# A change to a kernel

A Trainium2 kernel in Tile for eight cores. Each change is traced through the code before it is run; then its result is given, and at the end why.

## The inputs

From the reference program:

~~~python
kernel_name = 'mk_seq_preln_d1_jaxref_r4_7b0c52'
~~~

The reference program's inputs, by name, type and shape, before any split over the cores:

~~~text
L0_attn_x: bfloat16 [2, 2048, 256]
L0_attn_Wq: bfloat16 [256, 256]
L0_attn_Wk: bfloat16 [256, 256]
L0_attn_Wv: bfloat16 [256, 256]
L0_attn_Wb: bfloat16 [256, 4]
L0_attn_conv_q: bfloat16 [256, 1, 4]
L0_attn_conv_k: bfloat16 [256, 1, 4]
L0_attn_conv_v: bfloat16 [256, 1, 4]
L0_attn_g: bfloat16 [64]
L0_attn_Wo: bfloat16 [256, 256]
L0_ffn_centroids: bfloat16 [8, 256]
L0_ffn_routing_bias: bfloat16 [8]
L0_ffn_Wfc_r: bfloat16 [8, 1024, 256]
L0_ffn_Wproj_r: bfloat16 [8, 256, 1024]
L0_ffn_Wfc_sh: bfloat16 [2, 1024, 256]
L0_ffn_Wproj_sh: bfloat16 [2, 256, 1024]
~~~

## The kernel

This version passes the check below. Parts that the changes do not touch are left out, as marked.

~~~python
import numpy as np
import ml_dtypes
import concourse.bass as bass
from concourse import mybir
from concourse.libnrt import PhysicalAddress
from concourse.replica_groups import get_dma_mask_from_physical, logical_to_physical_core_id
AF = mybir.ActivationFunctionType
ALU = mybir.AluOpType
AX = mybir.AxisListType
BF = mybir.dt.bfloat16
F32 = mybir.dt.float32
GROUPS = [list(range(8))]
def input_shard_spec():
    c8 = ("core_a", "core_b", "hbm")
    return {
        "L0_attn_x": ("core_a", ("core_b", "hbm"), None),
        "L0_ffn_Wfc_r": (c8, None, None),
        "L0_ffn_Wproj_r": (c8, None, None),
        "L0_ffn_Wfc_sh": ("core_a", ("core_b", "hbm"), None),
        "L0_ffn_Wproj_sh": ("core_a", None, ("core_b", "hbm")),
    }
def _consts():
    i = np.arange(128)
    I, J = i[:, None], i[None, :]
# ... lines 25 to 40 left out
    c["iota1"] = np.tile(np.arange(1, 65), (128, 1))
    c["iota65"] = np.tile(np.arange(65, 129), (128, 1))
    c["io8"] = np.tile(np.arange(8), (128, 4))
# ... lines 44 to 46 left out
    c["pini"] = np.tile(np.repeat([1.0, 0.0], 16)[None, :], (128, 1))
# ... lines 48 to 71 left out
def kernel(tc, ins, outs):
# ... lines 73 to 80 left out
    ):
        _n = [0]
        TAGS = {"ksq": "s1", "Ysb": "s1", "xn": "s2", "Pk": "s2", "diag": "s3", "lr0": "s3", "qkvT": "s4", "lr1": "s4"}
        KEEP = ("x", "pc", "cst", "idt", "xf", "xfb", "xfT", "cent", "rb", "mv2", "rs2", "s_pj", "ob", "acc", "g_sh", "g_fc0", "g_fc1", "g_pj0", "g_pj1")
        at_cm = tc.sbuf_pool(name="at", bufs=1)
        at = at_cm.__enter__()
        def T(shape, dt=BF, name="t"):
            _n[0] += 1
            return (sb if name in KEEP else at).tile(shape, dt, name=f"{name}_{_n[0]}", tag=TAGS.get(name, f"{name}_{_n[0]}"))
        def P(shape, dt=F32):
            _n[0] += 1
            return pp.tile(shape, dt, name=f"ps_{_n[0]}", tag="b")
        def H(shape, dt=F32):
            _n[0] += 1
            return pp.tile(shape, dt, name=f"ph_{_n[0]}", tag="b")
        E = mybir.EngineType
# ... lines 97 to 104 left out
        z0 = T([128, 1], F32, "z0")
        nc.gpsimd.memset(z0[:], 0.0)
        x_sb = T([128, 4, 256], BF, "x")
# ... lines 108 to 121 left out
        def ld_cw(i, q):
            q.dma_start(out=cw_b[:, i], in_=ins["L0_attn_conv_" + "qkv"[i]][:, :, :].rearrange("(k p) o j -> p k (o j)", p=128))
        def ld_w(i, q):
            q.dma_start(out=wqkv[:, i], in_=ins["L0_attn_W" + "qkv"[i]][:, :].rearrange("(k p) c -> p k c", p=128))
# ... lines 126 to 128 left out
        for hf in range(2):
# ... lines 130 to 137 left out
        def late_loads():
            nc.sync.dma_start(out=fs_n[:], in_=ins["L0_ffn_Wfc_sh"][0].rearrange("(t p) d -> p t d", p=128))
            nc.sync.dma_start(out=ps_n[:], in_=ins["L0_ffn_Wproj_sh"][0].rearrange("(t p) f -> p t f", p=128))
            nc.sync.dma_start(out=fr_n[:], in_=ins["L0_ffn_Wfc_r"][0].rearrange("(t p) d -> p t d", p=128))
            nc.sync.dma_start(out=cst[:, 128:], in_=cdram[:, 128:])
            for h in range(2):
                nc.sync.dma_start(out=g_b[64 * h:64 * h + 64, :], in_=ins["L0_attn_g"][:].unsqueeze(1))
            nc.sync.dma_start(out=wo_b[:], in_=ins["L0_attn_Wo"][:, :].rearrange("(k p) c -> p k c", p=128))
            nc.sync.dma_start(out=cent[:], in_=ins["L0_ffn_centroids"][:, :])
            nc.sync.dma_start(out=rb_b[:], in_=ins["L0_ffn_routing_bias"][:].partition_broadcast(128))
            nc.sync.dma_start(out=pr_n[:], in_=ins["L0_ffn_Wproj_r"][0].rearrange("(t p) f -> p t f", p=128))
        def C(k):
            o, w = coff[k]
            return cst[:, o:o + w]
        ident = idt[:]
        nc.scalar.preload_act_table_set("abs_reciprocal_sqrt_and_small")
        def warm(n, dep=None):
            wps = P([128, 512])
            for i in range(n):
                nc.tensor.matmul(wps[:], wsrc[:, 0:128], wsrc[:], start=True, stop=True)
        warm(12)
        def cp(eng, out, in_):
            if eng is nc.scalar:
                eng.copy(out, in_)
            else:
                eng.tensor_copy(out, in_)
        I32 = mybir.dt.int32
        def rsqrt(out, xin, n, np_=128, iters=2):
# ... lines 166 to 169 left out
            V = nc.vector
# ... lines 171 to 178 left out
        def diag_pool(i, ct):
            n = len(ct)
            nc.gpsimd.tensor_tensor(diag[:, i, ct[0]:ct[-1] + 1].rearrange("p a b c -> p (a b) c"),
                                    ident.unsqueeze(1).to_broadcast([128, 4 * n, 128]),
                                    cw_b[:, i, ct[0]:ct[-1] + 1].rearrange("p a b -> p (a b)").unsqueeze(2).to_broadcast([128, 4 * n, 128]),
                                    ALU.mult)
# ... lines 185 to 193 left out
        def xnT_t(t, eng):
            for k in range(2):
                nc.tensor.transpose(pts[t][:, k], xn[:, t, k * 128:k * 128 + 128], ident)
            cp(eng, xnT[:, :, 4 + 128 * t:132 + 128 * t], pts[t][:])
        for hf in range(2):
# ... lines 199 to 222 left out
        def w_sh(eng):
            pt = P([128, 2, 256], BF)
            for k in range(2):
                for f in range(2):
                    nc.tensor.transpose(pt[:, k, f * 128:f * 128 + 128], fs_n[:, f, k * 128:k * 128 + 128], ident)
            cp(eng, s_sh[:, 0], pt[:])
            pt = P([128, 2, 256], BF)
            for f in range(2):
                for k in range(2):
                    nc.tensor.transpose(pt[:, f, k * 128:k * 128 + 128], ps_n[:, k, f * 128:f * 128 + 128], ident)
            cp(eng, s_sh[:, 1], pt[:])
        def w_fc(k, eng):
            for h in range(2):
                pt = P([128, 4, 128], BF)
                for f in range(4):
                    nc.tensor.transpose(pt[:, f], fr_n[:, 4 * h + f, k * 128:k * 128 + 128], ident)
                cp(eng, s_fc[:, k, h * 512:h * 512 + 512], pt[:].rearrange("p f c -> p (f c)"))
        def w_pj(h, eng):
            pt = P([128, 2, 256], BF)
            for f in range(2):
                for k in range(2):
                    nc.tensor.transpose(pt[:, f, k * 128:k * 128 + 128], pr_n[:, k, (2 * h + f) * 128:(2 * h + f) * 128 + 128], ident)
            cp(eng, s_pj[:, 2 * h:2 * h + 2], pt[:])
# ... lines 246 to 248 left out
        bc_list = [(g_sh, s_sh[:].rearrange("p a b c -> p (a b c)")),
                   (g_fc[0], s_fc[:, 0]), (g_fc[1], s_fc[:, 1]),
                   (g_pj[0], s_pj[:, 0:4].rearrange("p a b -> p (a b)")),
                   (g_pj[1], s_pj[:, 4:8].rearrange("p a b -> p (a b)"))]
        def gather(dst, src):
            with tc.collective(replica_groups=GROUPS, shared_outs=[dst[:]], sems=1) as cc:
                (recv,) = cc.sems
                inc = cc.remote_dma_broadcast_einops(dst[:], src, remote_sem=recv, repeat="R p f -> S p R f")
                cc.wait_inc(recv, 16, acquire=[dst[:]])
        qkvT = T([128, 3, 2, 516], BF, "qkvT")
        def qkv(i, e0, e1):
            for ct in range(2):
                pq = P([128, 512])
                for k in range(2):
                    nc.tensor.matmul(pq[:], wqkv[:, i, k, ct * 128:ct * 128 + 128], xnT[:, k, 4:516],
                                     start=(k == 0), stop=(k == 1))
                cp(e0 if ct == 0 else e1, qkvT[:, i, ct, 4:516], pq[:])
# ... lines 266 to 269 left out
        qT = T([128, 2, 512], BF, "qT")
# ... lines 271 to 274 left out
        def h64(ap):
            return ap.rearrange("p t (h d) -> p (t h) d", h=4)
        def bc(ap, n):
            return ap.unsqueeze(2).to_broadcast([128, n, 64])
        def conv_mm(pk, i, hf, t2s):
            for t2 in t2s:
                t = 2 * hf + t2
                for ct in range(2):
                    for j in range(4):
                        nc.tensor.matmul(pk[:, t2, ct * 128:ct * 128 + 128],
                                         qkvT[:, i, ct, t * 128 + j + 1:t * 128 + j + 129], diag[:, i, ct, j],
                                         start=(j == 0), stop=(j == 3))
        def conv_act(pk, hf, dst):
            nc.scalar.activation(dst[:, 2 * hf:2 * hf + 2], pk[:], AF.Silu)
        def conv_tok(pk, i, hf, dst, t2s):
            conv_mm(pk, i, hf, t2s)
            conv_act(pk, hf, dst)
        def conv_q(ct, pq, js):
            for j in js:
                nc.tensor.matmul(pq[:], diag[:, 0, ct, j], qkvT[:, 0, ct, j + 1:j + 513], start=(j == 0), stop=(j == 3))
            if js[-1] == 3:
                nc.scalar.activation(qT[:, ct], pq[:], AF.Silu)
        def k_sums(hf):
            s = slice(2 * hf, 2 * hf + 2)
            nc.vector.tensor_tensor(ksq[:, s], kt[:, s], kt[:, s], ALU.mult)
            nc.vector.reduce_sum(kss[:, 8 * hf:8 * hf + 8], h64(ksq[:, s]), axis=AX.X)
# ... lines 301 to 315 left out
        k_sums(0)
        pb = H([128, 4, 4])
        for t in range(4):
            for k in range(2):
                nc.tensor.matmul(pb[:, t], xnT[:, k, 4 + t * 128:4 + t * 128 + 128], wb[:, k], start=(k == 0), stop=(k == 1))
        nc.scalar.activation(beta[:], pb[:].rearrange("p t h -> p (t h)"), AF.Tanh, scale=0.5)
        rsqrt(rk[:], kss[:], 16)
        qkv(0, nc.scalar, nc.scalar)
# ... lines 324 to 328 left out
        rkb = T([128, 16], F32, "rkb")
        nc.gpsimd.tensor_scalar(beta[:], beta[:], 0.5, 0.5, ALU.mult, ALU.add)
        nc.vector.tensor_tensor(rkb[:], rk[:], beta[:], ALU.mult)
        kn = T([128, 4, 256], BF, "kn")
        kb = T([128, 4, 256], BF, "kb")
        vb = T([128, 4, 256], BF, "vb")
        knT = T([128, 2, 512], BF, "knT")
        kbT = T([128, 2, 512], BF, "kbT")
        c0, c1, s0, s1 = slice(0, 8), slice(8, 16), slice(0, 2), slice(2, 4)
        nc.gpsimd.tensor_tensor(h64(kb[:, s0]), h64(kt[:, s0]), bc(rkb[:, c0], 8), ALU.mult)
        nc.vector.tensor_tensor(h64(kn[:, s0]), h64(kt[:, s0]), bc(rk[:, c0], 8), ALU.mult)
        nc.vector.tensor_tensor(h64(kn[:, s1]), h64(kt[:, s1]), bc(rk[:, c1], 8), ALU.mult)
        nc.vector.tensor_tensor(h64(kb[:, s1]), h64(kt[:, s1]), bc(rkb[:, c1], 8), ALU.mult)
        gather(*bc_list[0])
        def H2():
            return H([128, 2, 128])
        def sq(name):
            return [T([128, 2, 128], BF, name + str(s)) for s in range(2)]
        L8, L8T, G, o8T, o16 = sq("L8"), sq("L8T"), sq("G"), sq("o8T"), sq("o16")
        AA = []
        M2 = lambda ap: ap.unsqueeze(1).to_broadcast([128, 2, 128])
        for s, (e1, e2) in enumerate(((nc.scalar, nc.scalar), (nc.scalar, nc.vector))):
            for src, dst, eng in ((kn, knT, e1), (kb, kbT, e2)):
                pt = H([128, 2, 2, 128], BF)
                for t2 in range(2):
                    for ct in range(2):
                        nc.tensor.transpose(pt[:, ct, t2], src[:, 2 * s + t2, ct * 128:ct * 128 + 128], ident)
                cp(eng, dst[:, :, 256 * s:256 * s + 256], pt[:].rearrange("p c t k -> p c (t k)"))
        conv_act(pv1, 1, vt)
        for s in range(2):
            pAT, pA = H2(), H2()
            for t2 in range(2):
                sl = slice(s * 256 + t2 * 128, s * 256 + t2 * 128 + 128)
                for ct in range(2):
                    nc.tensor.matmul(pAT[:, t2], knT[:, ct, sl], kbT[:, ct, sl], start=(ct == 0), stop=(ct == 1))
            for t2 in range(2):
                sl = slice(s * 256 + t2 * 128, s * 256 + t2 * 128 + 128)
                for ct in range(2):
                    nc.tensor.matmul(pA[:, t2], kbT[:, ct, sl], knT[:, ct, sl], start=(ct == 0), stop=(ct == 1))
            nc.vector.tensor_tensor(L8T[s][:], pAT[:], M2(C("nu8")), ALU.mult)
            nc.vector.tensor_tensor(L8[s][:], pA[:], M2(C("nl8")), ALU.mult)
            Ac, ATc = T([128, 2, 128], BF, "Ac%d" % s), T([128, 2, 128], BF, "ATc%d" % s)
            nc.scalar.copy(ATc[:], pAT[:])
            nc.scalar.copy(Ac[:], pA[:])
            AA.append((ATc, Ac))
        conv_q(0, P([128, 512]), range(4))
        for s in range(2):
            nc.gpsimd.tensor_tensor(G[s][:], L8[s][:], M2(ident), ALU.add)
        for s in range(2):
            nc.gpsimd.tensor_tensor(o8T[s][:], AA[s][0][:], M2(C("off8t")), ALU.mult)
        gather(*bc_list[1])
        for s in range(2):
            nc.gpsimd.tensor_tensor(o16[s][:], AA[s][1][:], M2(C("off16")), ALU.mult)
        for s, c8 in ((s0, c0), (s1, c1)):
            nc.gpsimd.tensor_tensor(h64(vb[:, s]), h64(vt[:, s]), bc(beta[:, c8], 8), ALU.mult)
        def mm(out, terms):
            for t in range(2):
                for n, (l, r) in enumerate(terms):
                    lt = l[:, t] if len(l.shape) == 3 else l
                    rt = r[:, t] if len(r.shape) == 3 else r
                    nc.tensor.matmul(out[:, t], lt, rt, start=(n == 0), stop=(n == len(terms) - 1))
        def stage(d1, t1, d2=None, t2=None):
            for s in range(2):
                p1 = H2()
                mm(p1, t1(s))
                if d2 is None:
                    if s == 0:
                        nc.scalar.copy(d1[s][:], p1[:])
                    else:
                        nc.vector.tensor_copy(d1[s][:], p1[:])
                else:
                    nc.scalar.copy(d1[s][:], p1[:])
                    p2 = H2()
                    mm(p2, t2(s))
                    nc.vector.tensor_copy(d2[s][:], p2[:])
        qe = T([128, 2, 512], BF, "qe")
        rq = T([128, 2, 8, 2], F32, "rq")
        P2, P2T = sq("P2"), sq("P2T")
        pq1 = P([128, 512])
        stage(P2, lambda s: [(L8T[s][:], L8[s][:])], P2T, lambda s: [(L8[s][:], L8T[s][:])])
        conv_q(1, pq1, (0,))
        Y, Q4T = sq("Y"), sq("Q4T")
        stage(Q4T, lambda s: [(P2[s][:], P2T[s][:]), (ident, ident)], Y, lambda s: [(P2T[s][:], G[s][:]), (ident, G[s][:])])
        conv_q(1, pq1, (1,))
        X, XT = sq("X8"), sq("X8T")
        stage(X, lambda s: [(Q4T[s][:], Y[s][:])], XT, lambda s: [(Y[s][:], Q4T[s][:])])
        conv_q(1, pq1, (2,))
        g32 = T([128, 1], F32, "g32")
        nc.vector.tensor_copy(g32[:], g_b[:])
        rb = T([128, 8], F32, "rb")
        nc.vector.tensor_copy(rb[:], rb_b[:])
        wo = T([128, 2, 256], BF, "wo")
        nc.vector.tensor_scalar(wo[:], wo_b[:], g32[:, 0:1], None, ALU.mult)
        Pm = sq("Pm")
        stage(Pm, lambda s: [(o8T[s][:], X[s][:])])
        conv_q(1, pq1, (3,))
        D, DT = sq("D"), sq("DT")
        stage(DT, lambda s: [(Pm[s][:], XT[s][:]), (ident, XT[s][:])], D, lambda s: [(XT[s][:], Pm[s][:]), (ident, X[s][:])])
        nc.gpsimd.tensor_tensor(qe[:], qT[:], qT[:], ALU.mult)
        N, NT = sq("N"), sq("NT")
        stage(N, lambda s: [(DT[s][:], o16[s][:])], NT, lambda s: [(o16[s][:], DT[s][:])])
        Q2T, Y2 = sq("Q2T"), sq("Y2")
        stage(Q2T, lambda s: [(N[s][:], NT[s][:]), (ident, ident)], Y2, lambda s: [(NT[s][:], D[s][:]), (ident, D[s][:])])
        Xf = sq("Xf")
        for s in range(2):
            p1 = H2()
            mm(p1, [(Q2T[s][:], Y2[s][:])])
            (nc.scalar.mul(Xf[s][:], p1[:], 3.0) if s == 0 else nc.vector.tensor_scalar(Xf[s][:], p1[:], 3.0, None, ALU.mult))
        Ysb = T([128, 4, 256], BF, "Ysb")
        Pk = T([128, 4, 256], BF, "Pk")
        Pv = T([128, 4, 256], BF, "Pv")
        pco = H([128, 2, 2, 8])
        pys = []
        for t in range(4):
            py = H([128, 256])
            nc.tensor.matmul(py[:], Xf[t // 2][:, t % 2], kn[:, t], start=True, stop=False)
            nc.tensor.matmul(py[:], C("idm2"), kn[:, t], start=False, stop=True)
            pys.append(py)
        for t in range(4):
            nc.scalar.copy(Ysb[:, t], pys[t][:])
            pv_eng = nc.gpsimd if t < 2 else nc.vector
            nc.vector.tensor_tensor(Pk[:, t], Ysb[:, t], kb[:, t], ALU.mult)
            pv_eng.tensor_tensor(Pv[:, t], Ysb[:, t], vb[:, t], ALU.mult)
        tc.keep_in_program_order(nc.scalar.preload_act_table_set("abs_reciprocal_sqrt_and_small"))
        nc.tensor.matmul(pco[:].rearrange("p a c n -> p (a c n)"), C("ones")[0:1], C("pini")[0:1], start=True, stop=False)
        for t in range(4):
            for ab, src in ((0, Pk), (1, Pv)):
                for ct in range(2):
                    nc.tensor.matmul(pco[:, ab, ct, 2 * t:2 * t + 2], src[:, t, ct * 128:ct * 128 + 128],
                                     C("chunk2" if ab else "nchunk2"), start=False, stop=(t == 3 and ab == 1 and ct == 1))
        cAB = T([128, 2, 2, 9], F32, "cAB")
        cA, cB = cAB[:, 0], cAB[:, 1]
        zer = T([128, 8], F32, "zer")
        nc.gpsimd.memset(zer[:], 0.0)
        nc.gpsimd.memset(cA[:, :, 0:1], 1.0)
        nc.gpsimd.memset(cB[:, :, 0:1], 0.0)
        for ct in range(2):
            nc.vector.tensor_tensor_scan(cA[:, ct, 1:9], pco[:, 0, ct], zer[:], 1.0, ALU.mult, ALU.add)
        cb = T([128, 2, 8], F32, "cb")
        nc.vector.tensor_copy(cb[:], pco[:, 1])
        for ct in range(2):
            nc.vector.tensor_tensor_scan(cB[:, ct, 1:9], pco[:, 0, ct], cb[:, ct], 0.0, ALU.mult, ALU.add)
        exd = T([128, 8, 4], F32, "exd")
        with tc.collective(replica_groups=GROUPS, shared_outs=[exd[:]], sems=1) as cc:
# ... lines 473 to 476 left out
        def spec(ap):
            return ap.rearrange("p k (n c) -> p k n c", c=64)[:, :, :, 0:2]
        pqs = H([128, 2, 16])
        for ct in range(2):
            nc.tensor.matmul(pqs[:, ct].rearrange("p (n c) -> p n c", c=2), C("head"),
                             qe[:, ct].rearrange("p (n c) -> p n c", c=64)[:, :, 0:2], start=True, stop=True)
        rqf = rq[:].rearrange("p k n c -> p (k n c)")
        nc.scalar.activation(rqf, pqs[:].rearrange("p k n -> p (k n)"), AF.Abs_reciprocal_sqrt, bias=z0[:, 0:1], scale=1.0)
        pvs = H([128, 2, 16])
        for ct in range(2):
            for t in range(4):
                nc.tensor.matmul(pvs[:, ct, 4 * t:4 * t + 4], vb[:, t, ct * 128:ct * 128 + 128], C("sel4"), start=True, stop=True)
        qn = T([128, 2, 8, 2], F32, "qn")
        nc.vector.tensor_tensor(qn[:], spec(qT[:]), rq[:], ALU.mult)
        sp = T([128, 2, 8, 3], BF, "sp")
        nc.vector.tensor_tensor(sp[:, :, :, 2:3], spec(kbT[:])[:, :, :, 1:2], spec(knT[:])[:, :, :, 0:1], ALU.mult)
        nc.vector.tensor_tensor(sp[:, :, :, 0:2], qn[:], spec(knT[:]), ALU.mult)
        pal = H([128, 24])
        for ct in range(2):
# ... lines 496 to 498 left out
        nc.vector.tensor_copy(wu[:, 1], pvs[:].rearrange("p k (n c) -> p k n c", c=2))
        nc.vector.memset(spec(qe[:]), 1.0 / 64)
        al = T([128, 8, 3], F32, "al")
        nc.vector.tensor_tensor(al[:], pal[:].rearrange("p (n c) -> p n c", c=3), pc[:, 40:43].unsqueeze(1).to_broadcast([128, 8, 3]), ALU.mult)
        w4 = wu[:].rearrange("p i k n c -> p (i k) n c")
        tmp8 = T([128, 4, 8], F32, "tmp8")
        nc.vector.tensor_tensor(tmp8[:], w4[:, :, :, 0], al[:, :, 2].unsqueeze(1).to_broadcast([128, 4, 8]), ALU.mult)
        nc.vector.tensor_tensor(w4[:, :, :, 1], w4[:, :, :, 1], tmp8[:], ALU.add)
        for i in range(2):
            nc.vector.tensor_tensor(wu[:, i], wu[:, i], al[:, :, 0:2].unsqueeze(1).to_broadcast([128, 2, 8, 2]), ALU.mult)
        adds = wu[:, 1]
        nc.vector.tensor_tensor(spec(qT[:]), qn[:], wu[:, 0], ALU.subtract)
        w_fc(1, nc.scalar)
        gather(*bc_list[2])
        w_pj(0, nc.scalar)
        w_pj(1, nc.scalar)
        gather(*bc_list[3])
        w_pj(2, nc.scalar)
        w_pj(3, nc.scalar)
        ev = exd[:].rearrange("p r (a c) -> p a c r", a=2)
        fAB = T([128, 2, 2, 8], F32, "fAB")
        for a in range(2):
            nc.vector.tensor_tensor(fAB[:, a], ev[:, a], pc[:, 16 + 8 * a:24 + 8 * a].unsqueeze(1).to_broadcast([128, 2, 8]), ALU.mult)
        nc.vector.tensor_tensor(fAB[:, 0], fAB[:, 0], pc[:, 32:40].unsqueeze(1).to_broadcast([128, 2, 8]), ALU.add)
        sS = T([128, 2, 8], F32, "sS")
        Sd = T([128, 2, 8], F32, "Sd")
        nc.vector.tensor_tensor_scan(sS[:].rearrange("p c r -> p (c r)"), fAB[:, 0].rearrange("p c r -> p (c r)"),
                                     fAB[:, 1].rearrange("p c r -> p (c r)"), 0.0, ALU.mult, ALU.add)
        for ct in range(2):
            nc.vector.scalar_tensor_tensor(Sd[:, ct], cA[:, ct, 0:8], sS[:, ct, 7:8], cB[:, ct, 0:8], ALU.mult, ALU.add)
        ou = [T([128, 2, 256], BF, "ou%d" % i) for i in range(2)]
        osq = [T([128, 2, 256], BF, "osq%d" % i) for i in range(2)]
        oh = [T([128, 2, 256], BF, "oh%d" % i) for i in range(2)]
        lb = [T([128, 2, 256], BF, "lb%d" % i) for i in range(2)]
        x2p = []
        st2 = T([128, 4, 6], F32, "st2")
        mv2 = T([128, 4, 2], F32, "mv2")
        ve2 = T([128, 4], F32, "ve2")
        rs2 = T([128, 4], F32, "rs2")
        nb2 = T([128, 4], F32, "nb2")
        xfb = T([128, 4, 256], BF, "xfb")
        def nbias(sl):
            nc.vector.scalar_tensor_tensor(nb2[:, sl], mv2[:, sl, 0], -1.0, rs2[:, sl], ALU.mult, ALU.mult)
        def xfb_act(t):
            nc.scalar.activation(xfb[:, t], x2p[t // 2][:, t % 2], AF.Identity, bias=nb2[:, t:t + 1], scale=rs2[:, t:t + 1])
        for hf in range(2):
            n4 = slice(4 * hf, 4 * hf + 4)
            nc.vector.tensor_tensor(ou[hf][:].rearrange("p k (n c) -> p k n c", c=64),
                                    qT[:, :, 256 * hf:256 * hf + 256].rearrange("p k (n c) -> p k n c", c=64),
                                    Sd[:, :, n4].unsqueeze(3).to_broadcast([128, 2, 4, 64]), ALU.mult)
            so = ou[hf][:].rearrange("p k (n c) -> p k n c", c=64)[:, :, :, 0:2]
            nc.vector.tensor_tensor(so, so, adds[:, :, n4], ALU.add)
            nc.vector.tensor_tensor(osq[hf][:], ou[hf][:], ou[hf][:], ALU.mult)
        for hf in range(2):
            pss = P([128, 2, 256])
            nc.tensor.matmul(pss[:], C("he_hi"), qe[:, :, 256 * hf:256 * hf + 256], start=True, stop=False)
            nc.tensor.matmul(pss[:], C("he_lo"), qe[:, :, 256 * hf:256 * hf + 256], start=False, stop=False)
            nc.tensor.matmul(pss[:], C("head"), osq[hf][:], start=False, stop=True)
            nc.scalar.activation(lb[hf][:], pss[:], AF.Abs_reciprocal_sqrt, bias=z0[:, 0:1], scale=1.0 / 64)
            nc.vector.tensor_tensor(oh[hf][:], ou[hf][:], lb[hf][:], ALU.mult)
        for hf in range(2):
            pw = P([128, 2, 256])
            x2p.append(pw)
            for t2 in range(2):
                t = 2 * hf + t2
                nc.tensor.matmul(pw[:, t2], ident, x_sb[:, t], start=True, stop=False)
                for ct in range(2):
                    nc.tensor.matmul(pw[:, t2], oh[hf][:, ct, t2 * 128:t2 * 128 + 128], wo[:, ct], start=False, stop=(ct == 1))
            h2 = slice(2 * hf, 2 * hf + 2)
            for t in (2 * hf, 2 * hf + 1):
                nc.vector.bn_stats(st2[:, t], pw[:, t % 2])
                nc.vector.bn_aggr(mv2[:, t], st2[:, t])
                if t == 2:
                    nbias(slice(0, 2))
                    xfb_act(0)
            nc.scalar.activation(rs2[:, h2], mv2[:, h2, 1], AF.Abs_reciprocal_sqrt, bias=eps[:, 0:1])
        xf = T([128, 4, 256], F32, "xf")
        xfT = T([128, 2, 512], BF, "xfT")
        pts = [H([128, 2, 128], BF) for t in range(4)]
        def xfb_dve(t):
            nc.vector.tensor_scalar(xfb[:, t], x2p[t // 2][:, t % 2], mv2[:, t, 0:1], rs2[:, t:t + 1], ALU.subtract, ALU.mult)
        def xfT_t(t):
            for k in range(2):
                nc.tensor.transpose(pts[t][:, k], xfb[:, t, k * 128:k * 128 + 128], ident)
            nc.vector.tensor_copy(xfT[:, :, 128 * t:128 * t + 128], pts[t][:])
        xfb_dve(1)
        nbias(slice(2, 4))
        xfb_act(2)
        tc.keep_in_program_order(nc.scalar.preload_act_table_set("gelu_and_others"))
        xfT_t(0)
        xfb_dve(3)
        xfT_t(1)
        xfT_t(2)
        xfT_t(3)
        at_cm.__exit__(None, None, None)
        wk_cm = tc.sbuf_pool(name="wk", bufs=1, reuse_waits="tile")
        wk = wk_cm.__enter__()
        def W(shape, dt=BF, name="w", tag=None):
            _n[0] += 1
            return wk.tile(shape, dt, name=f"{name}_{_n[0]}", tag=tag or f"{name}_{_n[0]}")
        def fc_w(e, k, f):
            if e < 8:
                return g_fc[k][:, e, f * 128:f * 128 + 128]
            r = (e - 8) * 4 + f // 2
            return g_sh[:, r, k * 256 + (f % 2) * 128:k * 256 + (f % 2) * 128 + 128]
        def pj_w(e, f):
            if e < 8:
                return g_pj[f // 4][:, e, (f % 4) * 256:(f % 4) * 256 + 256]
            r = (e - 8) * 4 + f // 2
            return g_sh[:, r, 512 + (f % 2) * 256:512 + (f % 2) * 256 + 256]
        io8 = C("io8").rearrange("p (t e) -> p t e", t=4)
        hs = [W([128, 8, 512], BF, "hs%d" % i) for i in range(2)]
        def fc1_sh(i):
            for f in range(8):
                p1 = P([128, 512])
                for k in range(2):
                    nc.tensor.matmul(p1[:], fc_w(8 + i, k, f), xfT[:, k], start=(k == 0), stop=(k == 1))
                nc.scalar.activation(hs[i][:, f], p1[:], AF.Gelu)
        ya = []
        def fc2_sh(i, ts):
            for t in ts:
                if i == 0 and t % 2 == 0:
                    ya.append(P([128, 2, 256]))
                for f in range(8):
                    nc.tensor.matmul(ya[t // 2][:, t % 2], hs[i][:, f, t * 128:t * 128 + 128], pj_w(8 + i, f),
                                     start=(i == 0 and t % 2 == 0 and f == 0), stop=False)
        V = nc.vector
        xfl = W([128, 4, 256], BF, "xfl")
        xlT = W([128, 2, 512], BF, "xlT")
        cT = W([128, 2, 8], BF, "cT")
        for t in range(4):
            V.tensor_scalar(xf[:, t], x2p[t // 2][:, t % 2], mv2[:, t, 0:1], rs2[:, t:t + 1], ALU.subtract, ALU.mult)
            V.tensor_tensor(xfl[:, t], xf[:, t], xfb[:, t], ALU.subtract)
        acc = T([128, 4, 256], F32, "acc")
        for hf in range(2):
            V.tensor_tensor(acc[:, 2 * hf:2 * hf + 2], x2p[hf][:], xf[:, 2 * hf:2 * hf + 2], ALU.add)
        fc1_sh(0)
        pc8 = H([128, 2, 8], BF)
        for k in range(2):
            nc.tensor.transpose(pc8[:, k], cent[:, k * 128:k * 128 + 128], ident[0:8, 0:8])
        V.tensor_copy(cT[:], pc8[:])
        for t in range(4):
            pt = H([128, 2, 128], BF)
            for k in range(2):
                nc.tensor.transpose(pt[:, k], xfl[:, t, k * 128:k * 128 + 128], ident)
            V.tensor_copy(xlT[:, :, 128 * t:128 * t + 128], pt[:])
        pr = H([128, 4, 8])
        for t in range(4):
            for n, (a, k) in enumerate(((xfT, 0), (xfT, 1), (xlT, 0), (xlT, 1))):
                nc.tensor.matmul(pr[:, t], a[:, k, t * 128:t * 128 + 128], cT[:, k], start=(n == 0), stop=(n == 3))
        raw = W([128, 4, 8], F32, "raw")
        bal = W([128, 4, 8], F32, "bal")
        mx = W([128, 4, 8], F32, "mx")
        mi = W([128, 4, 8], mybir.dt.uint32, "mi")
        V.tensor_tensor(bal[:], pr[:], rb[:].unsqueeze(1).to_broadcast([128, 4, 8]), ALU.add)
        V.tensor_copy(raw[:], pr[:])
        for t in range(4):
# ... lines 656 to 659 left out
        for j in range(2):
            V.tensor_tensor(oh2[:, j], io8, mi[:, :, j:j + 1].to_broadcast([128, 4, 8]), ALU.is_equal)
        sel = W([128, 4, 8], BF, "sel")
        V.tensor_tensor(sel[:], oh2[:, 0], oh2[:, 1], ALU.add)
# ... lines 664 to 677 left out
        SW = [W([128, 8, 64], BF, "SW%d" % t) for t in range(4)]
        def onehot(out, t, io):
            V.tensor_tensor(out, io.unsqueeze(1).to_broadcast([128, 8, 64]),
                            rank[:, t].unsqueeze(2).to_broadcast([128, 8, 64]), ALU.is_equal)
# ... lines 682 to 685 left out
        w2 = W([128, 2, 4], F32, "w2")
        V.tensor_tensor(ohr[:], oh2[:], raw[:].unsqueeze(1).to_broadcast([128, 2, 4, 8]), ALU.mult)
        V.reduce_sum(sg[:].rearrange("p j t -> p (j t)"), ohr[:].rearrange("p j t e -> p (j t) e"), axis=AX.X)
        nc.scalar.activation(sg[:], sg[:], AF.Tanh, scale=0.5)
        V.tensor_tensor(w2[:, 0], sg[:, 0], sg[:, 1], ALU.subtract)
        nc.scalar.activation(w2[:, 0], w2[:, 0], AF.Tanh, scale=0.25)
        V.tensor_scalar(w2[:, 1], w2[:, 0], -0.5, 0.5, ALU.mult, ALU.add)
        V.tensor_scalar(w2[:, 0], w2[:, 0], 0.5, 0.5, ALU.mult, ALU.add)
        V.tensor_tensor(ohr[:], oh2[:], w2[:].unsqueeze(3).to_broadcast([128, 2, 4, 8]), ALU.mult)
        wt = W([128, 4, 8], F32, "wt")
        V.tensor_tensor(wt[:], ohr[:, 0], ohr[:, 1], ALU.add)
        def weigh(eng, t):
            eng.tensor_tensor(SW[t][:], S1[t][:], wt[:, t].unsqueeze(2).to_broadcast([128, 8, 64]), ALU.mult)
        gather(*bc_list[4])
        for t in range(4):
            weigh(nc.gpsimd, t)
        fc2_sh(0, range(4))
        yT = [W([128, 2, 4, 2, 64], BF, "yT%d" % i) for i in range(2)]
        for i in range(2):
            nc.gpsimd.memset(yT[i][:], 0.0)
        _, ns = nc.values_load_multi_w_load_instructions(reg[0:1, 0:8], engines=[E.PE, E.DVE, E.Activation],
                                                         min_val=1, max_val=64)
        RR = []
        for eng, st_, m in ((nc.tensor, 64, 4), (nc.scalar, 64, 8), (nc.vector, 64, 8), (nc.vector, 128, 8)):
            rs_ = [eng.shape_register(i) for i in range(8)] if len(RR) < 3 else [eng.shape_register(8 + i) for i in range(8)]
            for g in range(2):
                eng.move_shape(rs_[4 * g:4 * g + 4], [[(1, ns[4 * g + i]), (st_, m)] for i in range(4)])
            RR.append(rs_)
        RP, RA, RV, RV2 = RR
        xgs, hes, Ps, ys = {}, {}, {}, {}
        def shp(ap, R, e):
            return ap if R is None else ap.shape_from_register(R[e])
        def pr_gather(p, S, pg):
            xgs[p] = W([128, 2, 2, 4, 64], BF, "xg", tag="xg%d" % (p % 2))
            for k in range(2):
                for t in range(4):
                    nc.tensor.matmul(pg[k][:, t], xfb[:, t, k * 128:k * 128 + 128], S[t][:, 2 * p:2 * p + 2],
                                     start=True, stop=True)
                cp(nc.scalar if k == 0 else V, xgs[p][:, k].rearrange("p e t c -> p t e c"), pg[k][:])
        def ex_fc1(e, p1s, dyn=True):
            hes[e] = W([128, 8, 4, 64], BF, "he", tag="he%d" % (e % 2))
            R, A = (RP, RA) if dyn else (None, None)
            for f2 in range(4):
                p1 = p1s(f2)
                for f in range(2):
                    for k in range(2):
                        nc.tensor.matmul(shp(p1[:, f], R, e), fc_w(e, k, 2 * f2 + f),
                                         shp(xgs[e // 2][:, k, e % 2], R, e), start=(k == 0), stop=(k == 1))
                nc.scalar.activation(shp(hes[e][:, 2 * f2:2 * f2 + 2].rearrange("p f t c -> p (f t) c"), A, e),
                                     shp(p1[:].rearrange("p f t c -> p (f t) c"), A, e), AF.Gelu)
        def ex_fc2(e, p2, dyn=True):
            R = RP if dyn else None
            for k in range(2):
                for f in range(8):
                    nc.tensor.matmul(shp(p2[:, k], R, e), pj_w(e, f)[:, k * 128:k * 128 + 128],
                                     shp(hes[e][:, f], R, e), start=(f == 0), stop=(f == 7))
            V.tensor_copy(shp(yT[(e // 2) % 2][:, :, :, e % 2].rearrange("p k t c -> p (k t) c"), RV2 if dyn else None, e),
                          shp(p2[:].rearrange("p k t c -> p (k t) c"), RV if dyn else None, e))
        def pr_P(p, S, pp_):
            for t in range(4):
                nc.tensor.transpose(pp_[:, t], S[t][:, 2 * p:2 * p + 2].rearrange("p e c -> p (e c)"), ident)
            Ps[p] = W([128, 4, 128], BF, "P", tag="P%d" % (p % 2))
            V.tensor_copy(Ps[p][:], pp_[:])
        def pr_ytr(p, py):
            ys[p] = W([128, 4, 256], BF, "y", tag="y%d" % (p % 2))
            for t in range(4):
                for k in range(2):
                    nc.tensor.transpose(py[:, t, k * 128:k * 128 + 128], yT[p % 2][:, k, t].rearrange("p e c -> p (e c)"), ident)
            for hf in range(2):
                cp(nc.scalar if hf == 0 else V, ys[p][:, 2 * hf:2 * hf + 2], py[:, 2 * hf:2 * hf + 2])
        def pr_scatter(p, dst, first=False):
            for t in range(4):
                nc.tensor.matmul(dst[t // 2][:, t % 2], Ps[p][:, t], ys[p][:, t], start=(first and t % 2 == 0),
                                 stop=(p == 3 and t % 2 == 1))
        def PG():
            return [P([128, 4, 2, 64]) for k in range(2)]
        def P1(f2):
            return P([128, 2, 4, 64])
        fc2_sh(1, range(0, 2))
        pr_gather(0, S1, PG())
        fc2_sh(1, range(2, 4))
        for e in range(8):
            p = e // 2
            ex_fc1(e, P1)
            if e % 2 == 0:
                if p < 3:
                    pr_gather(p + 1, S1, PG())
                if e:
                    ex_fc2(e - 1, P([128, 2, 4, 64]))
                pr_P(p, SW, P([128, 4, 128], BF))
            else:
                if p:
                    pr_ytr(p - 1, P([128, 4, 256], BF))
                ex_fc2(e - 1, P([128, 2, 4, 64]))
                if p:
                    pr_scatter(p - 1, ya)
        ex_fc2(7, P([128, 2, 4, 64]))
        pr_ytr(3, P([128, 4, 256], BF))
        pr_scatter(3, ya)
        big = nc.values_load(reg[0:1, 8:9], engines=[E.PE, E.Activation, E.DVE, E.Pool], min_val=0, max_val=128)
        with tc.If(big > 64):
            for t in range(4):
                onehot(S1[t][:], t, C("iota65"))
                weigh(V, t)
            yx = [P([128, 2, 256]) for hf in range(2)]
            pa = [P([128, 2, 4, 64]) for i in range(2)]
            pb = P([128, 4, 256], BF)
            pc_ = P([128, 4, 128], BF)
            for p in range(4):
                pr_gather(p, S1, [q[:].rearrange("p f t c -> p (f t c)").rearrange("p (t e c) -> p t e c", t=4, e=2) for q in pa])
                for e in (2 * p, 2 * p + 1):
                    ex_fc1(e, lambda f2: pa[f2 % 2], dyn=False)
                    ex_fc2(e, pa[0], dyn=False)
                pr_P(p, SW, pc_)
                pr_ytr(p, pb)
                pr_scatter(p, yx, first=(p == 0))
            for hf in range(2):
                V.tensor_tensor(acc[:, 2 * hf:2 * hf + 2], yx[hf][:], acc[:, 2 * hf:2 * hf + 2], ALU.add)
        ob = T([128, 4, 256], BF, "ob")
        for hf in range(2):
            V.tensor_tensor(ob[:, 2 * hf:2 * hf + 2], ya[hf][:], acc[:, 2 * hf:2 * hf + 2], ALU.add)
        ms.__exit__(None, None, None)
        of = W([128, 8, 1024], BF, "of")
        ofl = outs[0][:, :, :].flatten_outer_dims().rearrange("(r t p) d -> p r t d", r=8, p=128)
        ofv = of[:].rearrange("p r (t d) -> p r t d", t=4)
        with tc.collective(replica_groups=GROUPS, shared_outs=[of[:]], sems=4) as cc:
            for arm in tc.SwitchCoreId([E.Pool, E.SP], n=128):
                base, rank = arm.logical - arm.logical % 8, arm.logical % 8
                def phys(r):
                    return logical_to_physical_core_id(base + r, arm.node_id_4)
                dst = PhysicalAddress.from_phys(phys(0), node_id=arm.node_id_4)
                for hf in range(2):
                    hs_ = slice(512 * hf, 512 * hf + 512)
                    if rank:
                        cc.remote_dma(of[:, rank, hs_], ob[:, 2 * hf:2 * hf + 2].rearrange("p t d -> p (t d)"),
                                      remote_sem=cc.sems[2 * hf + rank // 4], pid=dst.pnc, routing_id=dst.rid,
                                      dma_engine_mask=get_dma_mask_from_physical(phys(rank), phys(0)))
                if rank == 0:
                    cc.wait_entry_barrier(synchronizes=[of[:]])
                    nc.sync.dma_start(out=ofl[:, 0], in_=ob[:])
                    for hf in range(2):
                        for g, rs_ in enumerate((slice(1, 4), slice(4, 8))):
                            got = sum(get_dma_mask_from_physical(phys(r), phys(0)).bit_count() for r in range(rs_.start, rs_.stop))
                            cc.wait_inc(cc.sems[2 * hf + g], got, acquire=[of[:, rs_, 512 * hf:512 * hf + 512]])
                            for t in (2 * hf, 2 * hf + 1):
                                nc.sync.dma_start(out=ofl[:, rs_, t], in_=ofv[:, rs_, t])
        wk_cm.__exit__(None, None, None)
~~~

## The check

Each version is built for the chip and then run in the instruction-level simulator with its race detector on. The run must end, and the outputs must be finite and agree with the reference within bounds. A version can fail by a data race, a semaphore race, a deadlock, NaN or inf, wrong values, a read of memory that it has not written, or a refusal by the build. The simulator fills memory that was never written with NaN and refuses most reads of bytes that still belong to an earlier tile. Tile gives a tile its slot at its first write; tiles of one tag take their slots in the order in which the code first writes them, while other ready work may be reordered; a deadlock over slots is found when the kernel is built.

## Change 1, to the kernel above

~~~diff
--- before.py
+++ after.py
@@ -381,37 +381,37 @@
             nc.gpsimd.tensor_tensor(o16[s][:], AA[s][1][:], M2(C("off16")), ALU.mult)
         for s, c8 in ((s0, c0), (s1, c1)):
             nc.gpsimd.tensor_tensor(h64(vb[:, s]), h64(vt[:, s]), bc(beta[:, c8], 8), ALU.mult)
-        def mm(out, terms):
+        def mm(out, l, r, first=True):
             for t in range(2):
-                for n, (l, r) in enumerate(terms):
-                    lt = l[:, t] if len(l.shape) == 3 else l
-                    rt = r[:, t] if len(r.shape) == 3 else r
-                    nc.tensor.matmul(out[:, t], lt, rt, start=(n == 0), stop=(n == len(terms) - 1))
-        def stage(d1, t1, d2=None, t2=None):
+                nc.tensor.matmul(out[:, t], l[:, t], r[:, t], start=first, stop=first or t == 1)
+        def stage(d1, t1, d2=None, t2=None, add1=None, add2=None):
+            ps = []
             for s in range(2):
-                p1 = H2()
-                mm(p1, t1(s))
-                if d2 is None:
-                    if s == 0:
-                        nc.scalar.copy(d1[s][:], p1[:])
-                    else:
-                        nc.vector.tensor_copy(d1[s][:], p1[:])
+                ps.append([H2(), H2() if d2 is not None else None])
+                for p, add in zip(ps[s], (add1, add2)):
+                    if add is not None:
+                        nc.tensor.matmul(p[:], ident, add(s), start=True, stop=False)
+            for s in range(2):
+                p1, p2 = ps[s]
+                mm(p1, *t1(s), first=add1 is None)
+                if d2 is None and s == 1:
+                    nc.vector.tensor_copy(d1[s][:], p1[:])
                 else:
                     nc.scalar.copy(d1[s][:], p1[:])
-                    p2 = H2()
-                    mm(p2, t2(s))
+                if d2 is not None:
+                    mm(p2, *t2(s), first=add2 is None)
                     nc.vector.tensor_copy(d2[s][:], p2[:])
         qe = T([128, 2, 512], BF, "qe")
         rq = T([128, 2, 8, 2], F32, "rq")
         P2, P2T = sq("P2"), sq("P2T")
         pq1 = P([128, 512])
-        stage(P2, lambda s: [(L8T[s][:], L8[s][:])], P2T, lambda s: [(L8[s][:], L8T[s][:])])
+        stage(P2, lambda s: (L8T[s][:], L8[s][:]), P2T, lambda s: (L8[s][:], L8T[s][:]))
         conv_q(1, pq1, (0,))
         Y, Q4T = sq("Y"), sq("Q4T")
-        stage(Q4T, lambda s: [(P2[s][:], P2T[s][:]), (ident, ident)], Y, lambda s: [(P2T[s][:], G[s][:]), (ident, G[s][:])])
+        stage(Q4T, lambda s: (P2[s][:], P2T[s][:]), Y, lambda s: (P2T[s][:], G[s][:]), lambda s: M2(ident), lambda s: G[s][:])
         conv_q(1, pq1, (1,))
         X, XT = sq("X8"), sq("X8T")
-        stage(X, lambda s: [(Q4T[s][:], Y[s][:])], XT, lambda s: [(Y[s][:], Q4T[s][:])])
+        stage(X, lambda s: (Q4T[s][:], Y[s][:]), XT, lambda s: (Y[s][:], Q4T[s][:]))
         conv_q(1, pq1, (2,))
         g32 = T([128, 1], F32, "g32")
         nc.vector.tensor_copy(g32[:], g_b[:])
@@ -420,30 +420,31 @@
         wo = T([128, 2, 256], BF, "wo")
         nc.vector.tensor_scalar(wo[:], wo_b[:], g32[:, 0:1], None, ALU.mult)
         Pm = sq("Pm")
-        stage(Pm, lambda s: [(o8T[s][:], X[s][:])])
+        stage(Pm, lambda s: (o8T[s][:], X[s][:]))
         conv_q(1, pq1, (3,))
         D, DT = sq("D"), sq("DT")
-        stage(DT, lambda s: [(Pm[s][:], XT[s][:]), (ident, XT[s][:])], D, lambda s: [(XT[s][:], Pm[s][:]), (ident, X[s][:])])
+        stage(DT, lambda s: (Pm[s][:], XT[s][:]), D, lambda s: (XT[s][:], Pm[s][:]), lambda s: XT[s][:], lambda s: X[s][:])
         nc.gpsimd.tensor_tensor(qe[:], qT[:], qT[:], ALU.mult)
         N, NT = sq("N"), sq("NT")
-        stage(N, lambda s: [(DT[s][:], o16[s][:])], NT, lambda s: [(o16[s][:], DT[s][:])])
+        stage(N, lambda s: (DT[s][:], o16[s][:]), NT, lambda s: (o16[s][:], DT[s][:]))
         Q2T, Y2 = sq("Q2T"), sq("Y2")
-        stage(Q2T, lambda s: [(N[s][:], NT[s][:]), (ident, ident)], Y2, lambda s: [(NT[s][:], D[s][:]), (ident, D[s][:])])
+        stage(Q2T, lambda s: (N[s][:], NT[s][:]), Y2, lambda s: (NT[s][:], D[s][:]), lambda s: M2(ident), lambda s: D[s][:])
         Xf = sq("Xf")
-        for s in range(2):
-            p1 = H2()
-            mm(p1, [(Q2T[s][:], Y2[s][:])])
-            (nc.scalar.mul(Xf[s][:], p1[:], 3.0) if s == 0 else nc.vector.tensor_scalar(Xf[s][:], p1[:], 3.0, None, ALU.mult))
         Ysb = T([128, 4, 256], BF, "Ysb")
         Pk = T([128, 4, 256], BF, "Pk")
         Pv = T([128, 4, 256], BF, "Pv")
+        pys = []
+        for t in range(4):
+            py = H([128, 256])
+            nc.tensor.matmul(py[:], C("idm2"), kn[:, t], start=True, stop=False)
+            pys.append(py)
+        for s in range(2):
+            p1 = H2()
+            mm(p1, Q2T[s][:], Y2[s][:])
+            (nc.scalar.mul(Xf[s][:], p1[:], 3.0) if s == 0 else nc.vector.tensor_scalar(Xf[s][:], p1[:], 3.0, None, ALU.mult))
+        for t in range(4):
+            nc.tensor.matmul(pys[t][:], Xf[t // 2][:, t % 2], kn[:, t], start=False, stop=True)
         pco = H([128, 2, 2, 8])
-        pys = []
-        for t in range(4):
-            py = H([128, 256])
-            nc.tensor.matmul(py[:], Xf[t // 2][:, t % 2], kn[:, t], start=True, stop=False)
-            nc.tensor.matmul(py[:], C("idm2"), kn[:, t], start=False, stop=True)
-            pys.append(py)
         for t in range(4):
             nc.scalar.copy(Ysb[:, t], pys[t][:])
             pv_eng = nc.gpsimd if t < 2 else nc.vector
@@ -512,7 +513,6 @@
         gather(*bc_list[2])
         w_pj(0, nc.scalar)
         w_pj(1, nc.scalar)
-        gather(*bc_list[3])
         w_pj(2, nc.scalar)
         w_pj(3, nc.scalar)
         ev = exd[:].rearrange("p r (a c) -> p a c r", a=2)
@@ -541,37 +541,41 @@
             nc.vector.scalar_tensor_tensor(nb2[:, sl], mv2[:, sl, 0], -1.0, rs2[:, sl], ALU.mult, ALU.mult)
         def xfb_act(t):
             nc.scalar.activation(xfb[:, t], x2p[t // 2][:, t % 2], AF.Identity, bias=nb2[:, t:t + 1], scale=rs2[:, t:t + 1])
+        oeng = (nc.vector, nc.gpsimd)
         for hf in range(2):
             n4 = slice(4 * hf, 4 * hf + 4)
-            nc.vector.tensor_tensor(ou[hf][:].rearrange("p k (n c) -> p k n c", c=64),
-                                    qT[:, :, 256 * hf:256 * hf + 256].rearrange("p k (n c) -> p k n c", c=64),
-                                    Sd[:, :, n4].unsqueeze(3).to_broadcast([128, 2, 4, 64]), ALU.mult)
+            oeng[hf].tensor_tensor(ou[hf][:].rearrange("p k (n c) -> p k n c", c=64),
+                                   qT[:, :, 256 * hf:256 * hf + 256].rearrange("p k (n c) -> p k n c", c=64),
+                                   Sd[:, :, n4].unsqueeze(3).to_broadcast([128, 2, 4, 64]), ALU.mult)
             so = ou[hf][:].rearrange("p k (n c) -> p k n c", c=64)[:, :, :, 0:2]
             nc.vector.tensor_tensor(so, so, adds[:, :, n4], ALU.add)
             nc.vector.tensor_tensor(osq[hf][:], ou[hf][:], ou[hf][:], ALU.mult)
+        gather(*bc_list[3])
+        pss = [P([128, 2, 256]) for hf in range(2)]
         for hf in range(2):
-            pss = P([128, 2, 256])
-            nc.tensor.matmul(pss[:], C("he_hi"), qe[:, :, 256 * hf:256 * hf + 256], start=True, stop=False)
-            nc.tensor.matmul(pss[:], C("he_lo"), qe[:, :, 256 * hf:256 * hf + 256], start=False, stop=False)
-            nc.tensor.matmul(pss[:], C("head"), osq[hf][:], start=False, stop=True)
-            nc.scalar.activation(lb[hf][:], pss[:], AF.Abs_reciprocal_sqrt, bias=z0[:, 0:1], scale=1.0 / 64)
+            nc.tensor.matmul(pss[hf][:], C("he_hi"), qe[:, :, 256 * hf:256 * hf + 256], start=True, stop=False)
+            nc.tensor.matmul(pss[hf][:], C("he_lo"), qe[:, :, 256 * hf:256 * hf + 256], start=False, stop=False)
+        for hf in range(2):
+            x2p.append(P([128, 2, 256]))
+            nc.tensor.matmul(x2p[hf][:], ident, x_sb[:, 2 * hf:2 * hf + 2], start=True, stop=False)
+        for hf in range(2):
+            nc.tensor.matmul(pss[hf][:], C("head"), osq[hf][:], start=False, stop=True)
+            nc.scalar.activation(lb[hf][:], pss[hf][:], AF.Abs_reciprocal_sqrt, bias=z0[:, 0:1], scale=1.0 / 64)
             nc.vector.tensor_tensor(oh[hf][:], ou[hf][:], lb[hf][:], ALU.mult)
+            warm(2 - hf)
         for hf in range(2):
-            pw = P([128, 2, 256])
-            x2p.append(pw)
+            pw = x2p[hf]
             for t2 in range(2):
-                t = 2 * hf + t2
-                nc.tensor.matmul(pw[:, t2], ident, x_sb[:, t], start=True, stop=False)
                 for ct in range(2):
-                    nc.tensor.matmul(pw[:, t2], oh[hf][:, ct, t2 * 128:t2 * 128 + 128], wo[:, ct], start=False, stop=(ct == 1))
+                    nc.tensor.matmul(pw[:, t2], oh[hf][:, ct, t2 * 128:t2 * 128 + 128], wo[:, ct], start=False,
+                                     stop=(ct == 1 and t2 == 1))
             h2 = slice(2 * hf, 2 * hf + 2)
             for t in (2 * hf, 2 * hf + 1):
                 nc.vector.bn_stats(st2[:, t], pw[:, t % 2])
+            for t in (2 * hf, 2 * hf + 1):
                 nc.vector.bn_aggr(mv2[:, t], st2[:, t])
-                if t == 2:
-                    nbias(slice(0, 2))
-                    xfb_act(0)
             nc.scalar.activation(rs2[:, h2], mv2[:, h2, 1], AF.Abs_reciprocal_sqrt, bias=eps[:, 0:1])
+            warm(1 + 3 * hf)
         xf = T([128, 4, 256], F32, "xf")
         xfT = T([128, 2, 512], BF, "xfT")
         pts = [H([128, 2, 128], BF) for t in range(4)]
@@ -581,12 +585,13 @@
             for k in range(2):
                 nc.tensor.transpose(pts[t][:, k], xfb[:, t, k * 128:k * 128 + 128], ident)
             nc.vector.tensor_copy(xfT[:, :, 128 * t:128 * t + 128], pts[t][:])
-        xfb_dve(1)
+        xfb_dve(0)
         nbias(slice(2, 4))
         xfb_act(2)
+        xfb_dve(1)
+        xfb_act(3)
         tc.keep_in_program_order(nc.scalar.preload_act_table_set("gelu_and_others"))
         xfT_t(0)
-        xfb_dve(3)
         xfT_t(1)
         xfT_t(2)
         xfT_t(3)
@@ -750,15 +755,17 @@
             ys[p] = W([128, 4, 256], BF, "y", tag="y%d" % (p % 2))
             for t in range(4):
                 for k in range(2):
-                    nc.tensor.transpose(py[:, t, k * 128:k * 128 + 128], yT[p % 2][:, k, t].rearrange("p e c -> p (e c)"), ident)
+                    nc.tensor.transpose(py[t // 2][:, t % 2, k * 128:k * 128 + 128], yT[p % 2][:, k, t].rearrange("p e c -> p (e c)"), ident)
             for hf in range(2):
-                cp(nc.scalar if hf == 0 else V, ys[p][:, 2 * hf:2 * hf + 2], py[:, 2 * hf:2 * hf + 2])
+                cp(nc.scalar if hf == 0 else V, ys[p][:, 2 * hf:2 * hf + 2], py[hf][:])
         def pr_scatter(p, dst, first=False):
             for t in range(4):
                 nc.tensor.matmul(dst[t // 2][:, t % 2], Ps[p][:, t], ys[p][:, t], start=(first and t % 2 == 0),
                                  stop=(p == 3 and t % 2 == 1))
         def PG():
             return [P([128, 4, 2, 64]) for k in range(2)]
+        def PY():
+            return [P([128, 2, 256], BF) for i in range(2)]
         def P1(f2):
             return P([128, 2, 4, 64])
         fc2_sh(1, range(0, 2))
@@ -775,12 +782,12 @@
                 pr_P(p, SW, P([128, 4, 128], BF))
             else:
                 if p:
-                    pr_ytr(p - 1, P([128, 4, 256], BF))
+                    pr_ytr(p - 1, PY())
                 ex_fc2(e - 1, P([128, 2, 4, 64]))
                 if p:
                     pr_scatter(p - 1, ya)
         ex_fc2(7, P([128, 2, 4, 64]))
-        pr_ytr(3, P([128, 4, 256], BF))
+        pr_ytr(3, PY())
         pr_scatter(3, ya)
         big = nc.values_load(reg[0:1, 8:9], engines=[E.PE, E.Activation, E.DVE, E.Pool], min_val=0, max_val=128)
         with tc.If(big > 64):
@@ -789,7 +796,7 @@
                 weigh(V, t)
             yx = [P([128, 2, 256]) for hf in range(2)]
             pa = [P([128, 2, 4, 64]) for i in range(2)]
-            pb = P([128, 4, 256], BF)
+            pb = [P([128, 2, 256], BF) for i in range(2)]
             pc_ = P([128, 4, 128], BF)
             for p in range(4):
                 pr_gather(p, S1, [q[:].rearrange("p f t c -> p (f t c)").rearrange("p (t e c) -> p t e c", t=4, e=2) for q in pa])
~~~

### Trace

1. The hunks, in order.
- `mm`/`stage`: addends become a first matmul `ident @ add(s)` over the whole tile. Up to four `H2()` tiles (tag "b") are opened per stage.
- Stage calls: terms become pairs plus `M2(ident)`, `G`, `XT`, `X`, `D` addends.
- `Xf`/`pys`: the `idm2` matmul comes first, then `Xf`, then the accumulating matmul. `pco` is created afterwards.
- `gather(*bc_list[3])` moves below the `ou` loop.
- `oeng`: `ou[1]` is multiplied on GpSimd.
- `pss` becomes two tiles, `x2p` is opened early with one start over 512 columns, and `warm` calls are added.
- `bn_aggr` regroups. `xfb` rows are redistributed between DVE and ACT.
- `pr_ytr`: `py` becomes a pair of `[128, 2, 256]` BF tiles, through `PY()` and through `pb` in the `If`.

2. Does the stage accumulation lose a partial sum? With an addend, `nc.tensor.matmul(p[:], ident, add(s), start=True, stop=False)` covers both t blocks (256 fp32, 1 KiB of one bank). `mm(first=False)` then runs t=0 with start False, stop False, and t=1 with start False, stop True. The single start precedes every accumulation in that bank. Without an addend, t=0 is start/stop and t=1 is start/stop. The second start clears only the bits of the finished t=0 block, and the Trainium skill's PSUM page says that the data stays. Sums agree: Q4T = P2ᵀP2T + I, Y = P2TᵀG + G, and likewise for DT, D, Q2T and Y2. `M2(ident)` is a step-0 moving read with 256 columns, within 512.

3. Are the addends written in time? `G` comes from GpSimd before the stages. `X`, `XT` come from the X stage, and `D` from the DT/D stage, under the same names. Closed by `nc.vector.tensor_copy(d2[s][:], p2[:])` and its ACT partner.

4. Do stage slots jam? During the chain `pq1` is held from its first write in `conv_q(1, pq1, (0,))` to js 3. A stage holds four tiles, giving five in all. The next stage's four addend matmuls need a fourth slot only once an earlier copy drains, and that copy depends on matmuls issued earlier on PE. No wait points forward.

5. `pys`: four tiles open with `C("idm2"), kn[:, t], start=True`, then two `p1` tiles, making six. `p1` drains into `Xf`. The later `Xf[t // 2][:, t % 2], kn[:, t], start=False, stop=True` adds into separate banks. `pco` is a seventh at most, and the `Ysb` copies drain `pys`. The sum is the same two terms in the other order.

6. Gather 3: `s_pj[:, 0:4]` is written by `w_pj(0)` and `w_pj(1)`, both above the new place. `g_pj[0]` is first read by `pj_w` in the expert loop, far below. Moving the call leaves its own `cc.wait_inc(recv, 16, ...)` with it.

7. `ou[1]` on GpSimd: operands `qT`, `Sd` and `ou` are all SBUF tiles from `T`, so the PSUM ban does not apply. The next reader, `so` on DVE, is another engine, and Tile supplies that semaphore.

8. `x2p`: `matmul(x2p[hf][:], ident, x_sb[:, 2 * hf:2 * hf + 2], start=True, stop=False)` fills 512 fp32, one bank. Four accumulating matmuls follow, the last with stop at ct=1, t2=1. `bn_stats` comes after. Slots: pss 2, x2p 2, one or more `wps`. The `wps` tiles have no reader, so their release follows their own matmuls.

9. `xfb`: rows 0 and 1 come from `xfb_dve`, rows 2 and 3 from `xfb_act`. The latter read `nb2[:, 2:4]`, written by `nbias(slice(2, 4))`. Nothing reads `nb2[:, 0:2]` now. All four rows are written before `xfT_t`.

10. `pr_ytr` indices: t=0..3 write `py[t // 2][:, t % 2, ...]`, i.e. py[0] rows 0,1 and py[1] rows 0,1. `ys[p][:, 2 * hf:2 * hf + 2]` reads `py[hf][:]`. Shapes match. In the main loop both tiles drain at once into `ys`; with `ya` holding two slots, six rotate, and each rotating tile is released after its own copy.

11. How many tag "b" tiles are live in the `If`? All tiles go through `pp.tile(..., tag="b")`. Some are 2 KiB, such as `P([128, 512])` in F32, so every slot of the tag is a bank. PSUM has 8 banks per partition, so at most 8 slots exist, whatever the unseen pool line says. A half-size BF pair therefore does not share one bank.
- `ya[0]`, `ya[1]`: opened in `fc2_sh(0, ...)` and read after the `If` by `V.tensor_tensor(ob[...], ya[hf][:], acc[...], ALU.add)`. They are live throughout: 2.
- `pa`: 2. `yx`: 2. `pc_`: 1. `pb`: formerly 1, now `[P([128, 2, 256], BF) for i in range(2)]`: 2.
The old total is 2+2+2+1+1 = 8, exactly all the banks. The new total is 9.

12. Could one be released before the ninth is first written? Trip p=0 in first-write order: `pr_gather` writes pa[0], pa[1] (4 with `ya`); `ex_fc1` and `ex_fc2` reuse them; `pr_P` writes `pc_` (5); `pr_ytr` writes pb[0], pb[1] (7); `pr_scatter` at t=0 writes yx[0] (8); at t=2 it writes yx[1], the ninth. The eight holders' last uses are: `pa`, `pc_`, `pb` in trip p=3; `yx[0]` after the loop; `ya` after the `If`. Trips p=1 to 3 write the very same tiles, and `yx[1]` is needed in every `pr_scatter`.

13. Could reordering help? `yx` accumulates over p=0..3, with only p=0 having start at t=0 and t=2, so yx[1]'s first write must precede its later matmuls. `pr_scatter` at p=3 reads `ys[3]`, while `ys` and `Ps` use only two tags each (`p % 2`), so trip 2 cannot rewrite `ys[0]`'s slot before trip 0's scatter has read it. Thus `pb`, `pa` and `pc_` cannot reach their last use before yx[1] gets a slot, and yx[1] has no slot until one of them does. The cycle is closed. It does not depend on whether `big > 64` holds at run time, since slots are assigned at build.

14. Weighing: the stage rewrite, `pys`, `x2p` and the `xfb` split close. The extra `pb` tile in the conditional block makes nine simultaneously live one-bank tiles against eight banks, on every schedule. The forecast is a slot deadlock found at the build, before any simulation.

Verdict before the run: it deadlocks (chance of passing: 3 in 100).

### Result

The version deadlocked.

~~~text
concourse.bass_interp.DeadlockException: Deadlock detected!
Tile ps_352_1819 (needed by I-1808, BassTileConditionalBlock from kernel.py::793) is waiting for a slot of tag 'b' of pool 'ps' (bufs=8); only 2 of that tag's slots are held (by ps_266_1102, ps_267_1119), but this control-flow block can't start until as many are free as its body uses.
If the tiles on a line above must be live at the same time, raise bufs= for their tag or give some of them another tag.
Core 0, ins I-2259, InstTensorTensor from kernel.py::813 deadlocked waiting for instruction I-2256, InstTensorTensor from kernel.py::810 to complete in instruction I-2259
Core 0, ins I-2259, InstTensorTensor from kernel.py::813 deadlocked waiting for instruction I-1808, BassTileConditionalBlock from kernel.py::793 to start in instruction I-2259
Core 0, ins I-2260, InstTensorTensor from kernel.py::813 deadlocked waiting for instruction I-2257, InstTensorTensor from kernel.py::810 to complete in instruction I-2260
Core 0, ins I-2260, InstTensorTensor from kernel.py::813 deadlocked waiting for instruction I-2259, InstTensorTensor from kernel.py::813 to start in instruction I-2260
Core 0, ins I-2265, BassTileSwitchBlock from kernel.py::819 deadlocked waiting for instruction I-2259, InstTensorTensor from kernel.py::813 to complete in instruction I-2265
Core 0, ins I-2265, BassTileSwitchBlock from kernel.py::819 deadlocked waiting for instruction I-2260, InstTensorTensor from kernel.py::813 to complete in instruction I-2265
Core 0, ins I-2714, BassTilePoolBoundary (release boundary of pool wk) from kernel.py::839 deadlocked waiting for instruction I-1929, InstMatmult from kernel.py::763 to complete in instruction I-2714
Core 0, ins I-2714, BassTilePoolBoundary (release boundary of pool wk) from kernel.py::839 deadlocked waiting for instruction I-2206, InstMatmult from kernel.py::737 to complete in instruction I-2714
[cut]
~~~

## Trying a fix

Steps 11 and 12 found it: the conditional block I-1808, waiting for tile ps_352_1819, needs seven free slots of tag 'b', while ps_266_1102 and ps_267_1119, likely `ya`, hold two of eight. The second `pb` tile must go; both halves fit one 2 KiB bank.

~~~diff
--- before.py
+++ after.py
@@ -797,5 +797,6 @@
             yx = [P([128, 2, 256]) for hf in range(2)]
             pa = [P([128, 2, 4, 64]) for i in range(2)]
-            pb = [P([128, 2, 256], BF) for i in range(2)]
+            pbt = P([128, 4, 256], BF)
+            pb = [pbt[:, 2 * i:2 * i + 2] for i in range(2)]
             pc_ = P([128, 4, 128], BF)
             for p in range(4):
~~~

The block's body then uses yx 2, pa 2, pb 1 and pc_ 1, six slots, which with `ya` make exactly eight. `pr_ytr` indexes the two views as it indexes tiles, and `pr_gather` already takes such views with `[:]`. The main loop keeps its `PY()` pairs, each freed after its copy. The remaining risk is a second fault hidden by the build failure, in the reordered stages or the early `x2p` start; their sums and start flags recount correctly. Chance of passing: 88 in 100.

The patched version passed the check.

The pass confirms that a body of six slots fits beside the two held ones, and that the reordered stages and early `x2p` start hid no second fault; no hunk was tested alone, and the patched version was not run on a chip. The patch cures the fault for the check. It gives up the separate banks for the two halves, inside the `If` only. "The second `pb` tile must go" is too strong: the block's slots and those held across it need one slot fewer in all, from any tile.

## Why change 1 failed

The message gives the deciding rule: the control-flow block "can't start until as many are free as its body uses". The holders cannot leave first, because the `ob` addition after the block reads both `ya[hf][:]` and `acc`, which the block's last loop updates. Before the change the body used six slots, which with the two held made exactly the eight of the tag.

On a chip. The build stops while the instructions are being ordered, so no program exists and nothing reaches a chip.

The trace in hindsight. The forecast was right, and step 11 decided it with its count of nine against eight.

Steps 12 and 13 give the wrong stopping point. Step 12 fills slots inside the block until `yx[1]`, "the ninth", finds none. The build stops earlier, before the block starts, because the block can't start until as many slots are free as its whole body uses. The reuse argument over trips p=0 to 3 was therefore not needed. Step 13's reason also does not reach `pa`: the slots of `ys` and `Ps` hold back the last uses of `pb` and `pc_`, but the last copy out of `pa[0]` goes into `yT[1]`, which by data waits only for the transposes of trip 1 that read it; what puts these behind `yx[1]` is the written order that the manual schedule gives PE. Step 13's claim about `pa`, and step 14's "on every schedule" so far as it rests on that claim, do not follow from the slots of `ys` and `Ps` alone. Step 14's nine stands as the seven slots that the block asks for and the two held across it, not as nine tiles shown to be live at one moment.

The patched version keeps the stages, `pys` and the `x2p` opening as change 1 wrote them and passes, which settles their slot doubts for the check.

To carry over. When a change adds a tile inside a `tc.If` body, add the slots of its tag that the whole body uses to those held across the block by other tiles still used after it, and compare the sum with the tag's `bufs`; the message shows that this block could not start until as many were free as its body uses.
